# Attention value matmuls with a 128-column moving operand, and a new order of score and maxima work on TensorE

A Trainium2 kernel in raw Bass, reviewed for correctness before it was run.

## The reference

~~~python
import numpy as np
import jax
import jax.numpy as jnp
def _softmax(x, axis=-1):
    return jax.nn.softmax(x, axis=axis)
def _gelu(x):
    return jax.nn.gelu(x, approximate=True)
def _silu(x):
    return jax.nn.silu(x)
def _sigmoid(x):
    return jax.nn.sigmoid(x)
def _layernorm(x, axis=-1, eps=1e-05):
    m = jnp.mean(x, axis=axis, keepdims=True)
    v = jnp.var(x, axis=axis, keepdims=True)
    return (x - m) / jnp.sqrt(v + eps)
def _scatter_add(tgt, idx, src, axis=0):
    return tgt.at[idx].add(src)
def _segment_sum(src, seg, n):
    return jax.ops.segment_sum(src, seg, n)
kernel_name = 'mk_xattn_ffn_d1_seqx_r8_200a4c'
def setup_inputs(seed: int=0):
    np.random.seed(seed)
    _w = jnp.asarray
    def _rec_inputs():
        import jax
        import jax.numpy as jnp
        _rk = jax.random.key(seed)
        x = -0.0002928 + 1 * jax.random.normal(jax.random.fold_in(_rk, 1), (4, 256, 128), jnp.float32)
        _lenS = 256 - jax.random.randint(jax.random.fold_in(_rk, 7), (4,), 0, max(1, 256 // 4) + 1, jnp.int32)
        _lenS2 = 256 - jax.random.randint(jax.random.fold_in(_rk, 8), (4,), 0, max(1, 256 // 4) + 1, jnp.int32)
        _ctx_1024P = jax.random.normal(jax.random.fold_in(_rk, 11), (4, 16, 128), jnp.float32)
        _ctx_1024c = jax.random.dirichlet(jax.random.fold_in(_rk, 511), 0.3 * jnp.ones((16,), jnp.float32), (4, 256))
        _ctx_1024t = jnp.einsum('bsk,bkd->bsd', _ctx_1024c, _ctx_1024P)
        _ctx_1024t = _ctx_1024t * jax.lax.rsqrt(jnp.mean(jnp.square(_ctx_1024t)) + 1e-12) * 0.953939
        ctx_1024 = -1.39393e-06 + 0.999914 * (_ctx_1024t + 0.3 * jax.random.normal(jax.random.fold_in(_rk, 611), (4, 256, 128), jnp.float32))
        return (x, ctx_1024)
    x, ctx_1024 = _rec_inputs()
    def _L0_xattn_setup():
        import jax, jax.numpy as jnp
        import numpy as np
        N_HEAD = 16
        MAX_SEQ_LEN = 256
        RATIO = 1
        NEG_INF = -jnp.inf
        def make_alibi_bias(n_head: int, max_seq_len: int, ratio: int) -> jnp.ndarray:
            s = jnp.arange(max_seq_len)[None, :] * ratio
            t = jnp.arange(max_seq_len * ratio)[:, None]
            bias = (s - t).astype(jnp.float32)
            bias = jnp.where(bias > 0, NEG_INF, bias)
            m = jnp.cumprod(jnp.full((n_head,), 2.0 ** (-8.0 / n_head), dtype=jnp.float32))
            return bias[None, :, :] * m[:, None, None]
        key = jax.random.key(seed)
        kq, kk, kv = jax.random.split(key, 3)
        B, T, D = (2, 256, 128)
        return {'q': jax.random.normal(kq, (B, T, D), dtype=jnp.float32), 'k': jax.random.normal(kk, (B, T, D), dtype=jnp.float32), 'v': jax.random.normal(kv, (B, T, D), dtype=jnp.float32)}
    _L0_xattn_all = _L0_xattn_setup()
    _L0_xattn_in = {k: v for k, v in _L0_xattn_all.items() if k in ()}
    del _L0_xattn_all
    def _L0_ffn_setup():
        import jax, jax.numpy as jnp
        import numpy as np
        HIDDEN = 128
        FFN = 512
        NUM_EXPERTS = 8
        TOP_K = 2
        BATCH, SEQ = (2, 256)
        key = jax.random.key(seed)
        ks = jax.random.split(key, 6)
        s_h = 1.0 / np.sqrt(HIDDEN)
        s_f = 1.0 / np.sqrt(FFN)
        return {'hidden_states': jax.random.normal(ks[0], (BATCH, SEQ, HIDDEN), jnp.float32), 'gate_w': jax.random.uniform(ks[1], (HIDDEN, NUM_EXPERTS), jnp.float32, -s_h, s_h), 'gate_b': jax.random.uniform(ks[2], (NUM_EXPERTS,), jnp.float32, -s_h, s_h), 'w1': jax.random.uniform(ks[3], (NUM_EXPERTS, HIDDEN, FFN), jnp.float32, -s_h, s_h), 'w3': jax.random.uniform(ks[4], (NUM_EXPERTS, HIDDEN, FFN), jnp.float32, -s_h, s_h), 'w2': jax.random.uniform(ks[5], (NUM_EXPERTS, FFN, HIDDEN), jnp.float32, -s_f, s_f)}
    _L0_ffn_all = _L0_ffn_setup()
    _L0_ffn_in = {k: v for k, v in _L0_ffn_all.items() if k in ('gate_w', 'gate_b', 'w1', 'w3', 'w2')}
    del _L0_ffn_all
    return {'x': x, 'ctx_1024': ctx_1024, 'L0_ffn_gate_w': _L0_ffn_in['gate_w'], 'L0_ffn_gate_b': _L0_ffn_in['gate_b'], 'L0_ffn_w1': _L0_ffn_in['w1'], 'L0_ffn_w3': _L0_ffn_in['w3'], 'L0_ffn_w2': _L0_ffn_in['w2']}
def reference(x, ctx_1024, L0_ffn_gate_w, L0_ffn_gate_b, L0_ffn_w1, L0_ffn_w3, L0_ffn_w2):
    import jax
    import jax.numpy as jnp
    def _L0_xattn_ref(q, k, v):
        import jax, jax.numpy as jnp
        import numpy as np
        N_HEAD = 16
        MAX_SEQ_LEN = 256
        RATIO = 1
        NEG_INF = -jnp.inf
        def make_alibi_bias(n_head: int, max_seq_len: int, ratio: int) -> jnp.ndarray:
            s = jnp.arange(max_seq_len)[None, :] * ratio
            t = jnp.arange(max_seq_len * ratio)[:, None]
            bias = (s - t).astype(jnp.float32)
            bias = jnp.where(bias > 0, NEG_INF, bias)
            m = jnp.cumprod(jnp.full((n_head,), 2.0 ** (-8.0 / n_head), dtype=jnp.float32))
            return bias[None, :, :] * m[:, None, None]
        B, T, D = q.shape
        S = k.shape[1]
        H = N_HEAD
        dh = D // H
        qh = q.reshape(B, T, H, dh).transpose(0, 2, 1, 3)
        kh = k.reshape(B, S, H, dh).transpose(0, 2, 1, 3)
        vh = v.reshape(B, S, H, dh).transpose(0, 2, 1, 3)
        scores = jnp.einsum('bhtd,bhsd->bhts', qh, kh) / jnp.sqrt(jnp.float32(dh))
        bias = make_alibi_bias(H, MAX_SEQ_LEN, RATIO)[:, -T:, -S:]
        attn = jax.nn.softmax(scores + bias[None], axis=-1)
        out = jnp.einsum('bhts,bhsd->bhtd', attn, vh)
        return out.transpose(0, 2, 1, 3).reshape(B, T, D)
    def _L0_ffn_ref(hidden_states, gate_w, gate_b, w1, w3, w2):
        import jax, jax.numpy as jnp
        import numpy as np
        HIDDEN = 128
        FFN = 512
        NUM_EXPERTS = 8
        TOP_K = 2
        BATCH, SEQ = (2, 256)
        B, S, D = hidden_states.shape
        T = B * S
        x = hidden_states.reshape(T, D)
        logits = x @ gate_w + gate_b
        probs = jax.nn.softmax(logits.astype(jnp.float32), axis=-1)
        top_w, top_idx = jax.lax.top_k(probs, TOP_K)
        top_w = top_w / jnp.sum(top_w, axis=-1, keepdims=True)
        combine = jnp.zeros((T, NUM_EXPERTS), jnp.float32)
        combine = combine.at[jnp.arange(T)[:, None], top_idx].set(top_w)
        combine = combine.astype(x.dtype)
        h = jax.nn.silu(jnp.einsum('td,edf->tef', x, w1)) * jnp.einsum('td,edf->tef', x, w3)
        out_e = jnp.einsum('tef,efd->ted', h, w2)
        out = jnp.einsum('ted,te->td', out_e, combine)
        return out.reshape(B, S, D)
    x = x + _L0_xattn_ref(_layernorm(x, axis=-1), ctx_1024, ctx_1024)
    x = x + _L0_ffn_ref(_layernorm(x, axis=-1), L0_ffn_gate_w, L0_ffn_gate_b, L0_ffn_w1, L0_ffn_w3, L0_ffn_w2)
    return x
_drawn_inputs = setup_inputs
def setup_inputs(seed=0):
    import zlib
    import numpy as np
    out = dict(_drawn_inputs(seed))
    spreads = {}
    factors = {'L0_ffn_gate_b': 4.325}
    for name, (base, spread) in spreads.items():
        noise = np.random.default_rng([zlib.crc32(name.encode()), seed]).standard_normal(out[name].shape)
        drawn = base * np.exp(spread * noise) if base else spread * noise
        out[name] = jnp.asarray(drawn.astype(out[name].dtype))
    for name, factor in factors.items():
        out[name] = (out[name] * factor).astype(out[name].dtype)
    return out
~~~

## The kernel before

This version passed the check below.

Parts that the change does not touch are left out, as marked.

~~~python
from contextlib import ExitStack
import numpy as np
import concourse.bass as bass
from concourse import mybir
P = 128
BATCH, SEQ, D = 4, 256, 128
HEADS, HEAD_DIM = 16, 8
EXPERTS, FFN, TOP_K = 8, 512, 2
EPS = 1e-5
TILES = BATCH * SEQ // P
TPB = SEQ // P
GROUPS = HEADS // 4
ROWS = 32
QK_COLS = 3 * HEAD_DIM
MAX_COL = QK_COLS + 4
VCOLS = HEAD_DIM + 1
HALF = HEADS // 2
SCORE_COLS = SEQ + P
FT = FFN // P
TOKENS = BATCH * SEQ
SLOTS = P
SLOT_TILES = TOP_K * TOKENS // SLOTS + EXPERTS - 1
SEEN = TOKENS - SEQ
EARLY = -(-(TOP_K * SEEN - EXPERTS * (SLOTS - 1)) // SLOTS)
LATER = SLOT_TILES - EARLY
PAD_TILES = SLOT_TILES - TOP_K * TOKENS // SLOTS
PADS = EXPERTS + PAD_TILES
SLOT_ROWS = EXPERTS * TOKENS + PAD_TILES * SLOTS
WEIGHT_COL, TARGET_COL = D, D + 1
TOKEN_COL = D + 2
ROW = D + 3
DIRECT = 2
STORED = SLOT_TILES - DIRECT
UP_BUFFERS = 6
UP_ROWS = D * 2 * FFN // SEQ
ROUNDS = tuple((TPB * b, TPB * (b + 1)) for b in range(BATCH))
NEVER = 3e38
def constants():
    def high(a):
        bits = np.ascontiguousarray(a, np.float32).view(np.uint32).astype(np.uint64)
        return ((bits + 0x800) & 0xFFFFF000).astype(np.uint32).view(np.float32)
    slope = np.cumprod(np.full(HEADS, 2.0 ** (-8.0 / HEADS), np.float32), dtype=np.float32)
    token = np.arange(SEQ, dtype=np.float32).reshape(TPB, P).T[:, :, None]
    q = np.zeros((P, TPB, HEADS, 8), np.float32)
    k = np.zeros((P, TPB, HEADS, 8), np.float32)
    down = (-token * slope).astype(np.float32)
    q[..., 0], q[..., 1] = high(slope), slope - high(slope)
# ... lines 48 to 70 left out
def build(nc, x, ctx_in, gate_w, gate_b, w2, up_w, consts, route, every_token, out, slots, results):
    F32, F32R, BF16 = mybir.dt.float32, mybir.dt.float32r, mybir.dt.bfloat16
    I32 = mybir.dt.int32
    ALU, ACT, AX = mybir.AluOpType, mybir.ActivationFunctionType, mybir.AxisListType
    ds = bass.ds
    with ExitStack() as stack:
        def sb(name, shape, dt=F32):
            return stack.enter_context(nc.sbuf_tensor(name, shape, dt))
        def sem(name):
            return stack.enter_context(nc.semaphore(name))
        n_const = TPB * HEADS * 8
        cf = sb("cf", [P, 3 * P + 2 * n_const])
        ident = cf[:, 0:P]
# ... lines 84 to 87 left out
        x_in = tokens[:, 0].rearrange("p (t d) -> p t d", d=D)
        x_norm = tokens[:, 1].rearrange("p (t d) -> p t d", d=D)
        q_nat = tokens[:, 2].rearrange("p (n r) -> p n r", r=ROWS)
        k_nat = tokens[:, 3].rearrange("p (n r) -> p n r", r=ROWS)
        k_in = sb("k_in", [P, TPB, D])
        gate_sb = sb("gate_sb", [P, EXPERTS])
        bias_sb = sb("bias_sb", [P, EXPERTS])
        w_down = sb("w_down", [P, EXPERTS * FFN])
        w_up = [sb(f"w_up{i}", [P, 2 * FFN]) for i in range(UP_BUFFERS)]
        n_shared = EXPERTS + 3 * EXPERTS * EXPERTS + LATER
        rc = sb("rc", [P, P + n_shared + TILES * TOP_K + PADS + TILES])
        token_no = sb("token_no", [P, TOKENS])
        bn = sb("bn", [P, TILES, 6])
        stats = sb("stats", [P, TILES * 2])
        veps = sb("veps", [P, TILES])
        power = sb("power", [P, TILES])
        rstd = sb("rstd", [P, TILES])
        qk_t = sb("qk_t", [P, GROUPS, 2, SEQ], F32R)
        q_max_t = sb("q_max_t", [P, GROUPS, SEQ], F32R)
        neg_max = sb("neg_max", [P, TPB, 4])
        max_nat = sb("max_nat", [P, TPB, 4, ROWS])
        nothing = sb("nothing", [P, 1])
        unused_silu = sb("unused_silu", [P, 1])
        zeros = sb("zeros", [P, TPB * D])
        v_nat = [sb(f"v_nat{i}", [P, TPB, HEADS, VCOLS]) for i in range(2)]
        probs = [[sb(f"probs{i}{h}", [P, 2, SCORE_COLS]) for h in range(2)] for i in range(2)]
        neg_mean = sb("neg_mean", [P, TILES])
        shift = sb("shift", [P, TILES])
        o_nat = [sb(f"o_nat{i}", [P, TPB, HALF, VCOLS]) for i in range(2)]
        r_den = sb("r_den", [P, TPB, HALF])
        attn = sb("attn", [P, TPB, HALF, HEAD_DIM])
        x_mid = sb("x_mid", [P, TILES, D])
        pads = sb("pads", [P, PADS, ROW])
        xm = sb("xm", [P, TILES, TOP_K, ROW])
        xt = sb("xt", [P, TOKENS])
        logits = sb("logits", [P, TILES, EXPERTS])
        top = sb("top", [P, TILES, 8])
        rest = sb("rest", [P, TILES, EXPERTS])
        before_b = sb("before_b", [P, P], BF16)
        ones_b = sb("ones_b", [P, P], BF16)
        chosen = sb("chosen", [P, TILES, EXPERTS], BF16)
        best = sb("best", [P, TILES, 8])
        others = sb("others", [P, TILES, EXPERTS])
        is_best = sb("is_best", [P, TILES, EXPERTS])
        ratio = sb("ratio", [P, TILES])
        bottom = sb("bottom", [P, TILES])
        limits = sb("limits", [P, 3])
        place = sb("place", [P, len(ROUNDS), TPB + 1, EXPERTS])
        own_place = sb("own_place", [P, TILES, EXPERTS])
# ... lines 137 to 161 left out
        banks = stack.enter_context(nc.psum_tensor("banks", [P, 8, 512], F32))
        s1 = banks[:, 0:2]
        s2 = [banks[:, 2:4], banks[:, 4:6]]
        pv = banks[:, 6]
        misc = banks[:, 7]
        g_ps = [banks[:, 0], banks[:, 1]]
        u_ps = [banks[:, 2], banks[:, 3]]
        y_ps = banks[:, 6, 0:D]
        xs_ps = banks[:, 5, 0:SLOTS]
        sums_ps = [banks[:, 4], banks[:, 7]]
        at = P
        first_slot = rc[:, at:at + EXPERTS]
        at += EXPERTS
        full, begun, up_to = (rc[:, at + i * EXPERTS * EXPERTS:at + (i + 1) * EXPERTS * EXPERTS]
                              .rearrange("p (e f) -> p e f", e=EXPERTS) for i in range(3))
        at += 3 * EXPERTS * EXPERTS
        tile_no = rc[:, at:at + LATER]
        at += LATER
        targets = rc[:, at:at + TILES * TOP_K].rearrange("p (t k) -> p t k", k=TOP_K)
        at += TILES * TOP_K
        unused = rc[:, at:at + PADS]
        own_token = rc[:, at + PADS:at + PADS + TILES]
        def round_logits(r):
            lo, hi = ROUNDS[r]
            return misc[:, SEQ:SEQ + (hi - lo) * EXPERTS].rearrange("p (t e) -> p t e", e=EXPERTS)
        def round_ranks(r):
            lo, hi = ROUNDS[r]
            bank = banks[:, 0] if r == BATCH - 2 else misc
            return bank[:, SEQ:SEQ + (hi - lo + 1) * EXPERTS]\
                .rearrange("p (t e) -> p t e", e=EXPERTS)
        k_rows = k_nat[:, :, 0:QK_COLS].rearrange("p n (r c) -> p n r c", c=HEAD_DIM)
        first_s1 = ((s1, banks[:, 5:7]), (banks[:, 2:4], s1), (banks[:, 5:7],))
        heads_out = pv[:, 0:TPB * HALF * VCOLS].rearrange("p (t h c) -> p t h c", t=TPB, c=VCOLS)
        def diagonal(bank):
            return bank.rearrange("p (a b) -> p a b", b=SEQ)[:, :, 0:P]
        const_in = sem("const_in")
        first_in = sem("first_in")
        k_loaded = sem("k_loaded")
        rest_in = sem("rest_in")
        gate_in = sem("gate_in")
        w_in = sem("w_in")
        route_in = sem("route_in")
        x1_ready = sem("x1_ready")
        q_high = sem("q_high")
        pads_zeroed = sem("pads_zeroed")
        pads_ready = sem("pads_ready")
        pads_in = sem("pads_in")
        slots_out = [sem(f"slots_out{i}") for i in range(2)]
        xs_in = [sem(f"xs_in{t}") for t in range(SLOT_TILES)]
        y_out = sem("y_out")
        tokens_in = sem("tokens_in")
        results_zeroed = sem("results_zeroed")
        y_in = [sem(f"y_in{i}") for i in range(TILES // TPB)]
        out_sem = sem("out_sem")
        dve_chain = sem("dve_chain")
        pool_chain = sem("pool_chain")
        masks_ready = sem("masks_ready")
# ... lines 219 to 223 left out
        stacked = sem("stacked")
        stack_kept = sem("stack_kept")
        s1_done = [sem(f"s1_done{i}") for i in range(2)]
        max_done = [sem(f"max_done{i}") for i in range(2)]
        max_split = sem("max_split")
        max_turned = sem("max_turned")
        q_max_ready = sem("q_max_ready")
        s2_done = [sem(f"s2_done{i}") for i in range(2)]
        exp_done = [sem(f"exp_done{i}") for i in range(2)]
        pv_done = [sem(f"pv_done{i}") for i in range(2)]
        pv_kept = sem("pv_kept")
# ... lines 235 to 262 left out
        sums_done = sem("sums_done")
        def after(n):
            return n + 1
        block = stack.enter_context(nc.Block())
        LAST = BATCH - 1
        @block.sync
        def _(sp):
# ... lines 270 to 328 left out
            sp.wait_ge(rows_ready, 2)
            sp.wait_ge(slots_out[1], 16 * TOP_K * SEQ // P)
            for t in range(EARLY, SLOT_TILES):
                load_slots([t])
# ... lines 333 to 343 left out
        def _(pe):
            for s in pv_done:
                pe.sem_inc(s, 1)
            def stack_group(g, bank):
                for nat, at in ((q_nat, 0), (k_nat, SEQ)):
                    for t in range(TPB):
                        src = nat[:, t * HEADS + 4 * g:t * HEADS + 4 * g + 4, :]
                        last = nc.tensor.transpose(bank[:, at + t * P:at + (t + 1) * P],
                                                   src.rearrange("p h r -> p (h r)"), ident)
                last.then_inc(stacked, 1)
            def masked(banks_, mask):
# ... lines 355 to 360 left out
            def wide_for_maxima(g, half, s1):
                for j in range(2):
                    q, k = qk_t[rows_of(half, j), g, 0, :], qk_t[rows_of(half, j), g, 1, :]
                    nc.tensor.matmul(s1[:, j, P:P + SEQ], q[:, P:SEQ], k[:, 0:SEQ],
                                     start=False, stop=False, skip_group_check=True)
            def narrow_for_maxima(g, half, s1):
# ... lines 367 to 371 left out
            def wide_for_exp(g, half):
                for j in range(2):
                    q, k = q_max_t[rows_of(half, j), g, :], qk_t[rows_of(half, j), g, 1, :]
                    nc.tensor.matmul(s2[half][:, j, 0:SEQ], k[:, 0:P], q[:, 0:SEQ],
                                     start=False, stop=False, skip_group_check=True)
            def narrow_for_exp(g, half):
                for j in range(2):
                    q, k = q_max_t[rows_of(half, j), g, :], qk_t[rows_of(half, j), g, 1, :]
                    last = nc.tensor.matmul(s2[half][:, j, SEQ:SEQ + P], k[:, P:SEQ], q[:, P:SEQ],
                                            start=False, stop=True, skip_group_check=True)
                last.then_inc(s2_done[half], 1)
            def scores_for_maxima(g, half, s1=s1):
                masked(s1, cb[:, 1, :])
                wide_for_maxima(g, half, s1)
                narrow_for_maxima(g, half, s1)
            def scores_for_exp(g, half):
                masked(s2[half], cb[:, 2, :])
                wide_for_exp(g, half)
                narrow_for_exp(g, half)
            def scores_for_both(exp_g, half, max_g):
                masked(s2[half], cb[:, 2, :])
                masked(s1, cb[:, 1, :])
                wide_for_exp(exp_g, half)
                wide_for_maxima(max_g, 1 - half, s1)
                narrow_for_exp(exp_g, half)
                narrow_for_maxima(max_g, 1 - half, s1)
            def values(n, half):
                b, g = n // GROUPS, n % GROUPS
                for j in range(2):
                    h = 4 * g + 2 * half + j
                    own, p = v_nat[b % 2][:, :, h, :], probs[g % 2][half][:, j]
                    out_h = heads_out[:, :, h % HALF, :]
                    nc.tensor.matmul(out_h[:, 0], p[:, 0:P], own[:, 0], start=True, stop=True,
                                     skip_group_check=True)
                    nc.tensor.matmul(out_h[:, 1], p[:, P:SEQ], own[:, 0], start=True, stop=False,
                                     skip_group_check=True)
                    last = nc.tensor.matmul(out_h[:, 1], p[:, SEQ:SCORE_COLS], own[:, 1],
                                            start=False, stop=True, skip_group_check=True)
                last.then_inc(pv_done[half], 1)
            def turn_max():
                for t in range(TPB):
                    last = nc.tensor.transpose(misc[:, t * P:(t + 1) * P],
                                               max_nat[:, t].rearrange("p h r -> p (h r)"), ident)
                last.then_inc(max_turned, 1)
            def turn_x(r, at=0):
                lo, hi = ROUNDS[r]
                for t in range(lo, hi):
                    last = nc.tensor.transpose(misc[:, at + (t - lo) * P:at + (t - lo + 1) * P],
                                               xm[:, t, 0, 0:D], ident)
                last.then_inc(x_turned, 1)
            def gate(r):
                lo, hi = ROUNDS[r]
                for t in range(lo, hi):
                    last = nc.tensor.matmul(round_logits(r)[:, t - lo, :],
                                            xt[:, t * P:(t + 1) * P], gate_sb[:],
                                            start=True, stop=True, skip_group_check=True)
# ... lines 428 to 452 left out
            pe.wait_ge(masks_ready, 1)
            pe.wait_ge(stack_kept, 1)
            scores_for_maxima(0, 0)
            stack_group(2, banks[:, 3])
            stack_group(3, banks[:, 4])
            scores_for_maxima(0, 1, first_s1[0][1])
            pe.wait_ge(stack_kept, 3)
            scores_for_maxima(1, 0, first_s1[1][0])
            pe.wait_ge(max_done[0], 1)
            scores_for_maxima(1, 1, first_s1[1][1])
            pe.wait_ge(stack_kept, GROUPS)
            keep_clock(4)
            pe.wait_ge(max_split, 1)
            turn_max()
            pe.wait_ge(max_done[1], 1)
            scores_for_maxima(2, 0, first_s1[2][0])
            keep_clock(4)
            pe.wait_ge(max_done[0], 2)
            pe.wait_ge(q_max_ready, 1)
            scores_for_exp(0, 0)
# ... lines 473 to 475 left out
            keep_clock(6)
            pe.wait_ge(max_done[0], 3)
            scores_for_exp(0, 1)
            def sequence(b, last_one):
                for g in range(GROUPS):
                    n = 4 * b + g
                    more = [not last_one or g + ahead < GROUPS for ahead in range(4)]
                    if more[1]:
                        pe.wait_ge(q_max_ready, n + 2)
                        pe.wait_ge(exp_done[0], after(n + 1))
                        if more[2]:
                            pe.wait_ge(max_done[0], n + 3)
                            pe.wait_ge(max_done[1], n + 2)
                            scores_for_both((g + 1) % GROUPS, 0, (g + 2) % GROUPS)
                        else:
                            scores_for_exp((g + 1) % GROUPS, 0)
                    if not last_one and g == 1:
                        pe.wait_ge(q_nat_ready, b + 2)
                        pe.wait_ge(k_nat_ready, b + 2)
                        stack_group(0, misc)
                    if more[1] and not more[3]:
                        pe.wait_ge(exp_done[1], after(n + 1))
                        scores_for_exp((g + 1) % GROUPS, 1)
                    if last_one and g == 1:
                        pe.wait_ge(x_kept, LAST)
                        gate(LAST - 1)
                    if g % 2 == 0:
                        pe.wait_ge(pv_kept, after(2 * b + g // 2))
                    pe.wait_ge(v_ready, b + 1)
                    pe.wait_ge(exp_done[0], after(n + 1))
                    values(n, 0)
                    if more[2]:
                        pe.wait_ge(max_split, n + 3)
                        pe.wait_ge(stack_kept, GROUPS * BATCH if last_one else n + 4)
                        if last_one and g == 1:
                            pe.wait_ge(logits_kept, LAST)
                        if 0 < b < LAST and g == 1:
                            pe.wait_ge(x_norm_ready, b)
                            turn_x(b - 1, SEQ)
                        if 0 < b < LAST and g == 2:
                            gate(b - 1)
                        if 0 < b < LAST and g == 3:
                            pe.wait_ge(chosen_ready, b)
                            rank(b - 1)
                        turn_max()
                    if more[1] and more[3]:
                        pe.wait_ge(exp_done[1], after(n + 1))
                        pe.wait_ge(max_done[1], n + 3)
                        pe.wait_ge(stack_kept, n + 4)
                        scores_for_both((g + 1) % GROUPS, 1, (g + 3) % GROUPS)
                    pe.wait_ge(exp_done[1], after(n + 1))
                    values(n, 1)
                    if not last_one and g:
                        pe.wait_ge(q_max_ready, n + 3)
                        if b and g == 1:
                            pe.wait_ge(x_kept, b)
                        if b and g == 2:
                            pe.wait_ge(logits_kept, b)
                        if b and g == 3:
                            pe.wait_ge(ranks_kept, b)
                        stack_group(g, misc)
                    if last_one and g == 1:
                        pe.wait_ge(chosen_ready, LAST)
                        pe.wait_ge(max_done[1], GROUPS * BATCH)
                        rank(LAST - 1)
                    if last_one and g == 0:
                        pe.wait_ge(q_max_ready, n + 3)
                        pe.wait_ge(x_norm_ready, LAST)
                        turn_x(LAST - 1)
            def turn_slots(t):
                pe.wait_ge(xs_in[t], 16)
                if t:
                    pe.wait_ge(xst_done, t)
                nc.tensor.transpose(xs_ps, xs[:, t, 0:D], ident).then_inc(xs_turned, 1)
# ... lines 550 to 576 left out
            def down(t):
                own = pe.value_load(tile_weights[0:1, t:t + 1], min_val=0,
                                    max_val=(EXPERTS - 1) * FFN)
                pe.wait_ge(mul_done, t + 1)
                if t:
                    pe.wait_ge(y_done, t)
                for j in range(FT):
                    last = nc.tensor.matmul(y_ps, hid[t % 2][:, j * P:(j + 1) * P],
                                            w_down[:, ds(own + j * D, D)],
                                            start=j == 0, stop=j == FT - 1,
                                            skip_group_check=True)
# ... lines 588 to 591 left out
            keep_clock(30)
            pe.wait_ge(pv_kept, after(2 * BATCH))
            pe.wait_ge(ranks_kept, LAST)
            turn_slots(0)
# ... lines 596 to 634 left out
        def _(act):
            for s in (*exp_done, pv_kept):
                act.sem_inc(s, 1)
            act.dma_start(cf[:], consts).then_inc(const_in, 16)
            act.wait_ge(k_loaded, 16)
            k_src = k_in[:].rearrange("p n (h c) -> p (n h) c", c=HEAD_DIM)
            nc.scalar.activation(k_rows[:, :, 2, :].bitcast(F32R), k_src, ACT.Copy)
            nc.scalar.activation(k_rows[:, :, 0, :].bitcast(F32R), k_src, ACT.Copy)
# ... lines 643 to 645 left out
            def keep_stack(g, bank, count):
                act.wait_ge(stacked, count)
                nc.scalar.activation(qk_t[:, g].rearrange("p a t -> p (a t)"), bank,
                                     ACT.Copy).then_inc(stack_kept, 1)
            def exponentials(g, half, n):
                g %= GROUPS
                act.wait_ge(s2_done[half], n + 1)
                if n >= 2:
                    act.wait_ge(pv_done[half], after(n - 1))
                nc.scalar.activation(probs[g % 2][half][:], s2[half][:, :, 0:SCORE_COLS], ACT.Exp)\
                    .then_inc(exp_done[half], 1)
            for g, bank in enumerate((misc, banks[:, 2], banks[:, 3], banks[:, 4])):
                keep_stack(g, bank, g + 1)
            for half in range(2):
                exponentials(0, half, 0)
            def queries_high(b):
                act.wait_ge(stacked, GROUPS * b)
                act.wait_ge(x1_ready, 1)
                src = x_norm[:, TPB * b:TPB * (b + 1), :].rearrange("p n (h c) -> p (n h) c",
                                                                    c=HEAD_DIM)
                rows = q_nat[:, :, 0:QK_COLS].rearrange("p n (r c) -> p n r c", c=HEAD_DIM)
                nc.scalar.activation(rows[:, :, 0:2, :].bitcast(F32R),
                                     src.unsqueeze(2).broadcast_to([P, TPB * HEADS, 2, HEAD_DIM]),
                                     ACT.Copy).then_inc(q_high, 1)
            def normalised(b):
# ... lines 671 to 675 left out
            def keep_sums(b, grp):
                act.wait_ge(pv_done[1], after(GROUPS * b + 2 * grp + 2))
                act.wait_ge(attn_done[grp], after(b))
                nc.scalar.activation(o_nat[grp][:], heads_out, ACT.Copy).then_inc(pv_kept, 1)
            def sequence(b, last_one):
                for g in range(GROUPS):
                    n = 4 * b + g
                    if last_one and g == GROUPS - 1:
                        nc.scalar.activation(unused_silu[:], nothing[:], ACT.Silu)
                    else:
# ... lines 686 to 695 left out
                    if not last_one:
                        keep_stack(g, misc, n + GROUPS + 1)
                    if 0 < b < LAST and g == 3:
                        gate_exponentials(b - 1)
# ... lines 700 to 748 left out
            for t in range(EARLY, SLOT_TILES):
                silu_gate(t)
                if t + 1 < SLOT_TILES:
                    keep_slots(t + 1)
        @block.gpsimd
        def _(pool):
            pool_steps = [0]
            def link(ins):
                pool_steps[0] += 1
                ins.then_inc(pool_chain, 1)
                pool.wait_ge(pool_chain, pool_steps[0])
            def none(n):
                return zeros[:, 0:n * HEAD_DIM].rearrange("p (n c) -> p n c", c=HEAD_DIM)
            k_src = k_in[:].rearrange("p n (h c) -> p (n h) c", c=HEAD_DIM)
            def low_keys():
                nc.gpsimd.tensor_tensor(k_rows[:, :, 1, :].bitcast(F32R), k_src,
                                        k_rows[:, :, 0, :], ALU.subtract).then_inc(k_nat_ready, 1)
            def keys(b):
                pool.wait_ge(k_loaded, 16 * b + 16)
                nc.gpsimd.tensor_tensor(k_rows[:, :, 2, :].bitcast(F32R), k_src,
                                        none(TPB * HEADS), ALU.add)
                link(nc.gpsimd.tensor_tensor(k_rows[:, :, 0, :].bitcast(F32R), k_src,
                                             none(TPB * HEADS), ALU.add))
                low_keys()
            def value_columns(b):
                pool.wait_ge(k_loaded, 16 * b + 16)
                if b > 1:
                    pool.wait_ge(pv_done[1], after(GROUPS * (b - 1)))
                for t in range(TPB):
                    src = k_in[:, t].rearrange("p (h c) -> p h c", c=HEAD_DIM)
                    last = nc.gpsimd.tensor_tensor(v_nat[b % 2][:, t, :, 0:HEAD_DIM], src,
                                                   none(HEADS), ALU.add)
                last.then_inc(v_ready, 1)
            def inverse_root(tiles, count):
                pool.wait_ge(var_ready, count)
                if count < 3 or count == BATCH + 2:
                    nc.gpsimd.tensor_tensor(rstd[:, tiles], veps[:, tiles], power[:, tiles],
                                            ALU.pow).then_inc(rstd_ready, 1)
                    return
                link(nc.gpsimd.tensor_tensor(rstd[:, tiles], veps[:, tiles], power[:, tiles],
                                             ALU.pow))
                nc.gpsimd.tensor_tensor(shift[:, tiles], neg_mean[:, tiles], rstd[:, tiles],
                                        ALU.mult).then_inc(rstd_ready, 1)
            nc.gpsimd.memset(power[:], -0.5)
            link(nc.gpsimd.memset(zeros[:], 0.0))
            inverse_root(slice(0, TPB), 1)
            pool.wait_ge(k_high, 1)
            low_keys()
            for own in v_nat:
                nc.gpsimd.memset(own[:, :, :, HEAD_DIM:VCOLS], 1.0)
            inverse_root(slice(TPB, TILES), 2)
            value_columns(0)
            nc.gpsimd.memset(pads[:], 0.0).then_inc(pads_zeroed, 1)
            nc.gpsimd.memset(ones_b[:], 1.0).then_inc(pool_chain, 1)
            pool_steps[0] += 1
            def scatter(t):
                for k in range(TOP_K):
                    nc.gpsimd.indirect_dma_start(
                        out=slots, out_offset=bass.IndirectOffsetOnAxis(place_i[:, t, k:k + 1], 0),
                        in_=xm[:, t, k, :], in_offset=None)\
                        .then_inc(slots_out[t * P // SEEN], 16)
            def places_given(r):
                pool.wait_ge(placed, r + 1)
                pool.wait_ge(payload_ready, r + 1)
                pool.wait_ge(x_copied[r], 16 if r < LAST else 1)
            for b in range(LAST):
                pool.wait_ge(stacked, GROUPS * (b + 1))
                keys(b + 1)
                value_columns(b + 1)
                if b:
                    inverse_root(slice(TPB * (b - 1), TPB * b), b + 2)
            pool.wait_ge(pads_in, 16 * (EXPERTS + 1))
            places_given(0)
            for t in range(*ROUNDS[0]):
# ... lines 823 to 835 left out
            for t in range(STORED):
                pool.wait_ge(y_done, t + 1)
                nc.gpsimd.indirect_dma_start(
                    out=results, out_offset=bass.IndirectOffsetOnAxis(
                        xs[:, t, TARGET_COL:TARGET_COL + 1].bitcast(I32), 0),
                    in_=y[:, t, :], in_offset=None).then_inc(y_out, 16)
        @block.vector
        def _(dve):
# ... lines 844 to 850 left out
            var = stats[:].rearrange("p (t c) -> p t c", c=2)[:, :, 1]
            def tile_sums(src, tiles):
                for t in tiles:
                    last = nc.vector.bn_stats(bn[:, t, :], src[:, t, :])
                link(last)
            def moments(tiles, scale):
                for t in tiles:
                    last = nc.vector.bn_aggr(stats[:, 2 * t:2 * t + 2], bn[:, t, :])
                link(last)
                at = slice(tiles[0], tiles[-1] + 1)
                if scale == 1.0:
                    mean = stats[:].rearrange("p (t c) -> p t c", c=2)[:, at, 0]
                    nc.vector.tensor_scalar(neg_mean[:, at], mean, -1.0, None, ALU.mult)
                nc.vector.tensor_scalar(veps[:, at], var[:, at], EPS, scale, ALU.add, ALU.mult)\
                    .then_inc(var_ready, 1)
            nc.vector.memset(nothing[:], 0.0)
# ... lines 867 to 870 left out
            tile_sums(x_in, range(0, TPB))
            moments(range(0, TPB), float(HEAD_DIM))
            dve.wait_ge(const_in, 16)
            nc.vector.tensor_copy(q_nat[:, :, QK_COLS:ROWS], q_const)
# ... lines 875 to 883 left out
            def queries(b_next):
                src = x_norm[:, ds(TPB * b_next, TPB), :].rearrange("p n (h c) -> p (n h) c",
                                                                    c=HEAD_DIM)
                rows = q_nat[:, :, 0:QK_COLS].rearrange("p n (r c) -> p n r c", c=HEAD_DIM)
                twice = [P, TPB * HEADS, 2, HEAD_DIM]
                link(nc.vector.tensor_tensor(
                    rows[:, :, 0:2, :].bitcast(F32R), src.unsqueeze(2).broadcast_to(twice),
                    nothing[:, 0:1].unsqueeze(2).unsqueeze(3).broadcast_to(twice), ALU.add))
                nc.vector.tensor_tensor(rows[:, :, 2, :].bitcast(F32R), src, rows[:, :, 0, :],
                                        ALU.subtract).then_inc(q_nat_ready, 1)
            def queries_low(b_next):
                src = x_norm[:, ds(TPB * b_next, TPB), :].rearrange("p n (h c) -> p (n h) c",
                                                                    c=HEAD_DIM)
                rows = q_nat[:, :, 0:QK_COLS].rearrange("p n (r c) -> p n r c", c=HEAD_DIM)
                dve.wait_ge(q_high, b_next)
                nc.vector.tensor_tensor(rows[:, :, 2, :].bitcast(F32R), src, rows[:, :, 0, :],
                                        ALU.subtract).then_inc(q_nat_ready, 1)
            def maxima(half, count, s1=s1):
# ... lines 902 to 905 left out
                nc.vector.tensor_reduce(neg_max[:, 0, hs], s1[:, :, 0:P], AX.X, ALU.max,
                                        negate=True)
                return nc.vector.tensor_reduce(neg_max[:, 1, hs], s1[:, :, P:P + SEQ], AX.X,
                                               ALU.max, negate=True).then_inc(max_done[half], 1)
            def split_maxima(count):
                if not (isinstance(count, int) and count == 1):
                    dve.wait_ge(max_turned, count - 1)
                dve.wait_ge(max_done[0], count)
                dve.wait_ge(max_done[1], count)
                link(nc.vector.tensor_tensor(max_nat[:, :, :, MAX_COL].bitcast(F32R), neg_max[:],
                                             nothing[:, 0:1].unsqueeze(2)
                                             .broadcast_to([P, TPB, 4]), ALU.add))
                nc.vector.tensor_tensor(max_nat[:, :, :, MAX_COL + 1].bitcast(F32R), neg_max[:],
                                        max_nat[:, :, :, MAX_COL], ALU.subtract)\
                    .then_inc(max_split, 1)
            def place_maxima(g, count):
                dve.wait_ge(max_turned, count)
                dve.wait_ge(stack_kept, count)
                nc.vector.tensor_tensor(q_max_t[:, g, :], misc[:, 0:SEQ],
                                        qk_t[:, g, 0, :].bitcast(F32), ALU.add)\
                    .then_inc(q_max_ready, 1)
            def finish_heads(b, grp):
                dve.wait_ge(pv_kept, after(2 * b + grp + 1))
                o = o_nat[grp]
                link(nc.vector.reciprocal(r_den[:], o[:, :, :, HEAD_DIM]))
                nc.vector.tensor_tensor(
                    attn[:], o[:, :, :, 0:HEAD_DIM],
                    r_den[:].unsqueeze(3).broadcast_to([P, TPB, HALF, HEAD_DIM]), ALU.mult)\
                    .then_inc(attn_done[grp], 1)
            def add_residual(b, grp):
                dve.wait_ge(attn_done[grp], after(b + 1))
                cols = slice(grp * HALF * HEAD_DIM, (grp + 1) * HALF * HEAD_DIM)
                return nc.vector.tensor_tensor(
# ... lines 939 to 1014 left out
            def give_places(r):
# ... lines 1016 to 1019 left out
                nc.vector.tensor_tensor(place[:, r, 0:hi - lo + 1], round_ranks(r),
                                        before.unsqueeze(1).broadcast_to([P, hi - lo + 1, EXPERTS]),
                                        ALU.add).then_inc(ranks_kept, 1)
                dve.wait_ge(ranks_kept, r + 1)
                nc.vector.tensor_tensor(own_place[:, ts], place[:, r, 0:hi - lo], chosen[:, ts],
# ... lines 1025 to 1090 left out
            def sequence(b, last_one):
                for g in range(GROUPS):
# ... lines 1093 to 1095 left out
                    if not last_one and g == 0:
                        dve.wait_ge(stacked, 4 * b + GROUPS)
                    if more[2]:
                        maxima(1, n + 3)
# ... lines 1100 to 1189 left out
_INS = ["x", "ctx_1024", "L0_ffn_gate_w", "L0_ffn_gate_b", "L0_ffn_w1", "L0_ffn_w3", "L0_ffn_w2"]
def kernel(**inputs):
# ... lines 1192 to 1203 left out
    args = [nc.dram_tensor(name, a.shape, mybir.dt.from_np(a.dtype), kind="ExternalInput").ap()
            for name, a in arrays.items()]
    out = nc.dram_tensor("out", (TOKENS, D), mybir.dt.float32, kind="ExternalOutput").ap()
    slots = nc.dram_tensor("slots", (SLOT_ROWS, ROW), mybir.dt.float32, kind="Internal").ap()
    results = nc.dram_tensor("results", (TOP_K * TOKENS + PADS * SLOTS, D), mybir.dt.float32,
# ... lines 1209 to 1213 left out
~~~

## The change

The value matmuls of the attention now stream 128 columns of `v_nat` instead of nine. Each head starts at its own column, and the heads run in ascending order, so every head overwrites the surplus columns left by the one before it. `v_nat` is padded to `VALUE_COLS` and filled with ones, and the two token tiles of the output are spaced `OUT_COLS` apart in the PSUM bank. In the steady loop, the second `scores_for_both` moves ahead of `turn_max`, so TensorE has work while VectorE splits the maxima.

~~~diff
--- before.py
+++ after.py
@@ -13,8 +13,11 @@
 ROWS = 32
 QK_COLS = 3 * HEAD_DIM
 MAX_COL = QK_COLS + 4
 VCOLS = HEAD_DIM + 1
+MOVING = P
+VALUE_COLS = (HEADS - 1) * VCOLS + MOVING
+OUT_COLS = SEQ // 4 * 3
 HALF = HEADS // 2
 SCORE_COLS = SEQ + P
 FT = FFN // P
 TOKENS = BATCH * SEQ
@@ -108,9 +111,9 @@
         max_nat = sb("max_nat", [P, TPB, 4, ROWS])
         nothing = sb("nothing", [P, 1])
         unused_silu = sb("unused_silu", [P, 1])
         zeros = sb("zeros", [P, TPB * D])
-        v_nat = [sb(f"v_nat{i}", [P, TPB, HEADS, VCOLS]) for i in range(2)]
+        v_nat = [sb(f"v_nat{i}", [P, TPB, VALUE_COLS]) for i in range(2)]
         probs = [[sb(f"probs{i}{h}", [P, 2, SCORE_COLS]) for h in range(2)] for i in range(2)]
         neg_mean = sb("neg_mean", [P, TILES])
         shift = sb("shift", [P, TILES])
         o_nat = [sb(f"o_nat{i}", [P, TPB, HALF, VCOLS]) for i in range(2)]
@@ -190,9 +193,10 @@
             return bank[:, SEQ:SEQ + (hi - lo + 1) * EXPERTS]\
                 .rearrange("p (t e) -> p t e", e=EXPERTS)
         k_rows = k_nat[:, :, 0:QK_COLS].rearrange("p n (r c) -> p n r c", c=HEAD_DIM)
         first_s1 = ((s1, banks[:, 5:7]), (banks[:, 2:4], s1), (banks[:, 5:7],))
-        heads_out = pv[:, 0:TPB * HALF * VCOLS].rearrange("p (t h c) -> p t h c", t=TPB, c=VCOLS)
+        sums_out = pv[:, 0:TPB * OUT_COLS].rearrange("p (t c) -> p t c", t=TPB)
+        heads_out = sums_out[:, :, 0:HALF * VCOLS].rearrange("p t (h c) -> p t h c", c=VCOLS)
         def diagonal(bank):
             return bank.rearrange("p (a b) -> p a b", b=SEQ)[:, :, 0:P]
         const_in = sem("const_in")
         first_in = sem("first_in")
@@ -398,10 +402,11 @@
             def values(n, half):
                 b, g = n // GROUPS, n % GROUPS
                 for j in range(2):
                     h = 4 * g + 2 * half + j
-                    own, p = v_nat[b % 2][:, :, h, :], probs[g % 2][half][:, j]
-                    out_h = heads_out[:, :, h % HALF, :]
+                    at, to = h * VCOLS, h % HALF * VCOLS
+                    own, p = v_nat[b % 2][:, :, at:at + MOVING], probs[g % 2][half][:, j]
+                    out_h = sums_out[:, :, to:to + MOVING]
                     nc.tensor.matmul(out_h[:, 0], p[:, 0:P], own[:, 0], start=True, stop=True,
                                      skip_group_check=True)
                     nc.tensor.matmul(out_h[:, 1], p[:, P:SEQ], own[:, 0], start=True, stop=False,
                                      skip_group_check=True)
@@ -503,8 +508,13 @@
                         pe.wait_ge(pv_kept, after(2 * b + g // 2))
                     pe.wait_ge(v_ready, b + 1)
                     pe.wait_ge(exp_done[0], after(n + 1))
                     values(n, 0)
+                    if more[1] and more[3]:
+                        pe.wait_ge(exp_done[1], after(n + 1))
+                        pe.wait_ge(max_done[1], n + 3)
+                        pe.wait_ge(stack_kept, n + 4)
+                        scores_for_both((g + 1) % GROUPS, 1, (g + 3) % GROUPS)
                     if more[2]:
                         pe.wait_ge(max_split, n + 3)
                         pe.wait_ge(stack_kept, GROUPS * BATCH if last_one else n + 4)
                         if last_one and g == 1:
@@ -517,13 +527,8 @@
                         if 0 < b < LAST and g == 3:
                             pe.wait_ge(chosen_ready, b)
                             rank(b - 1)
                         turn_max()
-                    if more[1] and more[3]:
-                        pe.wait_ge(exp_done[1], after(n + 1))
-                        pe.wait_ge(max_done[1], n + 3)
-                        pe.wait_ge(stack_kept, n + 4)
-                        scores_for_both((g + 1) % GROUPS, 1, (g + 3) % GROUPS)
                     pe.wait_ge(exp_done[1], after(n + 1))
                     values(n, 1)
                     if not last_one and g:
                         pe.wait_ge(q_max_ready, n + 3)
@@ -775,10 +780,12 @@
                 if b > 1:
                     pool.wait_ge(pv_done[1], after(GROUPS * (b - 1)))
                 for t in range(TPB):
                     src = k_in[:, t].rearrange("p (h c) -> p h c", c=HEAD_DIM)
-                    last = nc.gpsimd.tensor_tensor(v_nat[b % 2][:, t, :, 0:HEAD_DIM], src,
-                                                   none(HEADS), ALU.add)
+                    heads = v_nat[b % 2][:, t, 0:HEADS * VCOLS].rearrange("p (h c) -> p h c",
+                                                                          c=VCOLS)
+                    last = nc.gpsimd.tensor_tensor(heads[:, :, 0:HEAD_DIM], src, none(HEADS),
+                                                   ALU.add)
                 last.then_inc(v_ready, 1)
             def inverse_root(tiles, count):
                 pool.wait_ge(var_ready, count)
                 if count < 3 or count == BATCH + 2:
@@ -794,9 +801,9 @@
             inverse_root(slice(0, TPB), 1)
             pool.wait_ge(k_high, 1)
             low_keys()
             for own in v_nat:
-                nc.gpsimd.memset(own[:, :, :, HEAD_DIM:VCOLS], 1.0)
+                link(nc.gpsimd.memset(own[:], 1.0))
             inverse_root(slice(TPB, TILES), 2)
             value_columns(0)
             nc.gpsimd.memset(pads[:], 0.0).then_inc(pads_zeroed, 1)
             nc.gpsimd.memset(ones_b[:], 1.0).then_inc(pool_chain, 1)
~~~

## The check

The check is the build for the chip, then a run in the instruction-level simulator with its race detector on. The run must end, and the outputs must be finite and agree with the reference within bounds. The ways it can end:

A. it passes
B. a data race: two accesses to the same memory (SBUF, PSUM or DRAM) that nothing orders, a PSUM bank conflict among them
C. a semaphore race: a wait that different increments can meet, or an increment or clear that is not ordered with a wait and can change what the wait sees
D. deadlock or hang: instructions wait on each other for ever, whether the build finds the cycle, the simulator stops, or the run times out
E. NaN or inf turns up in an output or on the way
F. wrong values: finite, but they differ from the reference by more than the check allows
G. a read of memory that was never written or still holds another tile's data, or an access out of bounds
H. the build refuses the kernel: no space, an operand or instruction that the hardware rules do not allow, or a check of the builder such as low-precision accumulation
I. the chip stops the program with an error

## The review, before the run

**Value operand bounds.** `VALUE_COLS` is 15·9+128 = 263. Head 15 reads 135..262, which ends exactly at the tile's end. `link(nc.gpsimd.memset(own[:], 1.0))` writes every column, so the padding is never NaN. The memset now overlaps the bytes that `value_columns` writes, and `link` waits for it. The head view covers 0:144 and writes `0:HEAD_DIM` of each nine, so the denominator's ones column survives.

**Output bounds.** The last head of a half starts at 63 and ends at 191, under `OUT_COLS` = 192. Two tiles take 384 of 512 fp32, which is one bank. Tile 0 cannot spill into tile 1.

**Overwriting.** Heads run 4g, 4g+1 in `values(n, 0)` and 4g+2, 4g+3 in `values(n, 1)`, ascending over both groups of a half. Head h writes from 9·(h%8) upward, so it never touches an earlier head's nine columns. Surplus columns are finite and are either overwritten or unread.

**Accumulation bits.** The Trainium skill's PSUM page says a starting matmul clears written bits for the whole bank but leaves data. In tile 1 the starting matmul and its accumulating partner are adjacent and cover the same 128 columns. No other group is open in bank 6, so finished sums stay intact.

**Bank 6 reuse.** ACT reads `heads_out` after `pv_done[1]`. TensorE waits `pv_kept, after(2 * b + g // 2)` before each new half. Unchanged.

**`v_nat` reuse.** Wider reads stay inside the same buffer. `value_columns(b)` waits `pv_done[1], after(GROUPS * (b - 1))`, which covers all of batch b-2. `v_ready` covers every head's columns.

**`pool_chain`.** `link` counts the two added steps itself. The uncounted-wait memset of `ones_b` still raises `pool_steps`. No shown line of another engine waits on it.

**Moved scores, operands.** `s2[1]` is free after `exp_done[1]` n+1. `s1` is free after `max_done[1]` n+3. `qk_t` of group n+3 is ready after `stack_kept` n+4, and `q_max_t` of group n+1 after the earlier `q_max_ready` n+2. All these waits travel with the block or precede it.

**Deadlock.** The only new requirement on `turn_max` and the `turn_x`, `gate` and `rank` calls is that they follow `exp_done[1]` n+1. From n = 1 on, ACT's `keep_stack` for count n+4 follows the exponentials of group n, so `stack_kept` n+4 already implied it. At n = 0 the scores come from the prologue. `max_split` n+3 already implied `max_done[1]` n+3, because `split_maxima` waits for it. At b = 3 only g = 0 takes the moved block, and n+4 = 16 matches `GROUPS * BATCH`. No cycle appears.

**Lost orderings, the least trusted place.** The moved scores no longer follow `max_split` n+3 or `turn_max`.

First, `maxima(0, n+4)` rewrites `neg_max`, which `split_maxima(n+3)` reads. Both are on VectorE, and for half 0 `maxima` first waits `max_split`, `count - 1`, which is n+3 here. The prologue already issued the scores of group 1 without waiting for `max_split`, so this pattern is not new.

Second, a reader of bank 7 ordered after `turn_max` only through `s2_done[1]` or `s1_done[0]` would now collide with it. Candidates are the copy of `x_turned` data and the logits and ranks. The wait order `q_max_ready` then `x_kept`, `logits_kept` or `ranks_kept` suggests these come after `place_maxima`, which waits `max_turned`. An ACT copy behind `keep_sums` at g = 1 would also follow `values(n, 1)`, hence `turn_max`. These lines are partly hidden, so some risk remains.

**Space and numerics.** The growth is about 1.9 KiB per partition against roughly 150 KiB by estimate. The arithmetic of the kept columns is unchanged.

Chances: A 82%, B 8%, C 1%, D 3%, E 1%, F 2%, G 1%, H 2%, I 0%.

Forecast: A

## The result

The version passed the check. It also gave the right result on a Trainium2 chip.

## An earlier try

An earlier version of this change failed with a data race:

~~~text
RaceCondition: Single-core race (core 0)
WRITE(v_nat0) without proper synchronization with prior op WRITE(v_nat0) which is Pool instruction #10, but this WRITE is only synchronized with Pool instructions through #8.
Prior Instruction I-3382 :  PL Memset out=[dt.float32@v_nat0_set:[[526, 128], [1, 526]]] mode=Const constant=1065353216 
Current Instruction I-3387 :  PL TensorTensor wait:S[k_loaded]>=16 out=[dt.float32@v_nat0_set:[[526, 128], [9, 16], [1, 8]]] in=[dt.float32@k_in_set:[[256, 128], [1, 128]], dt.float32@zeros_set:[[256, 128], [1, 128]]] op=AluOpType.add 
~~~

From that version to this one:

~~~diff
--- before.py
+++ after.py
@@ -796,19 +796,19 @@
                                              ALU.pow))
                 nc.gpsimd.tensor_tensor(shift[:, tiles], neg_mean[:, tiles], rstd[:, tiles],
                                         ALU.mult).then_inc(rstd_ready, 1)
             nc.gpsimd.memset(power[:], -0.5)
             link(nc.gpsimd.memset(zeros[:], 0.0))
             inverse_root(slice(0, TPB), 1)
             pool.wait_ge(k_high, 1)
             low_keys()
             for own in v_nat:
-                nc.gpsimd.memset(own[:], 1.0)
+                link(nc.gpsimd.memset(own[:], 1.0))
             inverse_root(slice(TPB, TILES), 2)
             value_columns(0)
             nc.gpsimd.memset(pads[:], 0.0).then_inc(pads_zeroed, 1)
             nc.gpsimd.memset(ones_b[:], 1.0).then_inc(pool_chain, 1)
             pool_steps[0] += 1
             def scatter(t):
                 for k in range(TOP_K):
                     nc.gpsimd.indirect_dma_start(
                         out=slots, out_offset=bass.IndirectOffsetOnAxis(place_i[:, t, k:k + 1], 0),
~~~

## Which parts matter

Each of these was run through the same check:

- the change without its part at lines 507 to 507 (from `if more[2]:`) of the kernel before: deadlocked ("DeadlockException: Deadlock detected! / simulate(): machine quiescent with 11 timeline(s) still parked — deadlock: /   core 0 I-2880: parked on SemWait { wait: SyncWait { sync_type: semaphore, id: 163, ant_name: Some("s2_done1"), wait_mode: sem_ge_imm, wait_value: Some(2), wait_reg: None }, receive_overhead_ns: 8 }")
- the change without its part at lines 521 to 525 (from `if more[1] and more[3]:`) of the kernel before: failed with a data race ("PsumBankConflict: PSUM bank conflict (core 0): Activation READ(banks) and the earlier PE WRITE(banks) both use PSUM bank 4, partitions 0-31, and nothing orders them: the earlier instruction is PE instruction #183 and engine Activation is only synchronized with PE instructions through #178. Two engines may not access one 2048-byte PSUM bank within the same 32-partition quadrant at the same time, reads included and whether or not their bytes overlap (here partitions 0-127 on PE and 0-127 on Activation): the bank is one single-ported RAM per partition and t")
- the change without its part at lines 779 to 798 (from `last = nc.gpsimd.tensor_tensor(v_nat[b % 2][:, t, :, 0:HEAD_DIM], src,`) of the kernel before: was refused by the build ("IndexError: too many indices for AP: access pattern is 3-dimensional, but 4 were indexed /   line 1215, in kernel: build(nc, *args, out, slots, results) /   line 758, in build: @block.gpsimd")

## Why

**The fill of `v_nat`.** The earlier try decides this place. It had `nc.gpsimd.memset(own[:], 1.0)` without `link`, and the race detector named that memset and the `TensorTensor` writing `v_nat0` in `value_columns(0)`.

Before the change, the memset wrote only `HEAD_DIM:VCOLS`, one column in nine, while `value_columns` wrote the other eight. The two were disjoint and needed no order. Filling the whole tile made them overlap. The intervening `inverse_root(slice(TPB, TILES), 2)` supplies no wait that covers the fill: with `count < 3` it returns before any `link`, and its wait on `var_ready` does not cover the memset. Now `link(nc.gpsimd.memset(own[:], 1.0))` waits for each fill. Whether the second fill also needs its link was not run.

**Bounds of the wide operand.** Head 15 starts at column 135 and reads 128 columns, to 262. `VALUE_COLS` is 263, so the read ends at the tile's edge, and the fill has written every padding column. In the output, the last head of a half starts at 63 and writes through 190, below `OUT_COLS` = 192. Two tiles take 384 of the bank's 512 columns.

With the tiles still spaced 72 columns apart, writes 128 columns wide to tile 0 would have covered finished heads of tile 1, giving finite wrong sums if such slices were built at all (not run).

**Surplus columns.** A later head starts nine columns further right, so it never touches an earlier head's nine columns. The next head of the half overwrites the surplus, and `heads_out` reads only the first 72 columns of each tile. This depends on ascending order; a descending order would destroy finished heads (not run). The starting and accumulating matmuls for `out_h[:, 1]` are adjacent and cover the same 128 columns.

**The moved scores.** Their three waits move with them: `exp_done[1]` for the exponentials' read of `s2[1]`, `max_done[1]` for `s1`, and `stack_kept` for `qk_t`. `q_max_ready` for the next group was already waited for at the top of the trip.

The run without the inserted block shows that this call must remain. It parked on `s2_done1` reaching 2, which matches `act.wait_ge(s2_done[half], n + 1)` with n = 1. On TensorE, the prologue's `scores_for_exp(0, 1)` supplies one increment. The second comes from the moved call in trip n = 0. With that call gone, the next ones for half 1 are the `scores_for_exp` calls in the last sequence. TensorE reaches those only after `pe.wait_ge(exp_done[1], after(n + 1))` of trip n = 1, and that wait needs the parked exponentials. Whether TensorE stops there or at an earlier wait is not shown.

The run that kept the old block as well shows that the call must happen only once. The second copy's waits name the same values and are already met, while the first copy's `s2_done[1]` has released ScalarE. This is consistent with the reported conflict on bank 4, part of `s2[1]`: ScalarE reads while an unordered TensorE write is outstanding.

**Bank 7.** `turn_max` now follows the moved scores but keeps its waits on `max_split` and `stack_kept`. Some readers of this bank are in omitted lines. The passing run reports no conflict there, but the printed code does not pin down each ordering.

**Not settled.** The run using the old indexing on the new three-dimensional tile was refused with an `IndexError`; it says nothing about ordering. No run separates the wider operand from the reordering, and no timing is shown.

## On a chip

The result states that this version gave the right result on a Trainium2 chip, so its values are confirmed there for that run. The simulator pass alone does not show that the wider operand or the new order is faster, and nothing shown measures it. What the chip would do with the unlinked fill of the earlier try is not shown.

## The review in hindsight

The forecast was right. One deciding step was "The memset now overlaps the bytes that `value_columns` writes, and `link` waits for it", which is exactly the place where the earlier try raced. The other was "All these waits travel with the block or precede it", supported by the bank and semaphore walk for `s1`, `s2[1]`, `qk_t` and `q_max_t`.

The review put its least trust in lost orderings, and there left open the readers of bank 7 that might have depended on the old position of `turn_max`. That doubt rested on partly hidden lines and could not be closed from the printed code; the run reported nothing there. The runs point to the Pool fill and to the single issue of the moved call as the sensitive places. The review covered the ordering of the fill in one sentence, and did not say that the old memset needed no link because its columns were disjoint.

## What to carry to other kernels

When a fill or write is widened, compare its new footprint with every other read and write of those bytes, those on the same engine included: two writes that needed no order while disjoint may need one once they overlap, as the earlier try showed. When work is moved within an instruction stream, carry its waits with it, look for accesses that only its old place ordered, and check that it is issued exactly once. Leaving it out starved a semaphore, and issuing it twice ended in a conflict on a PSUM bank that the first issue releases to a reader.
